# A change to a kernel

A Trainium2 kernel in raw Bass. Each change is traced through the code before it is run; then its result is given, and at the end why.

## The inputs

From the reference program:

~~~python
kernel_name = 'mk_xattn_ffn_d2_seqx_r4_b799e8'
~~~

The reference program's inputs, by name, type and shape:

~~~text
x: float32 [8, 256, 256]
ctx_1024: float32 [8, 256, 256]
mask_BxSxS2_bk1: bool [8, 256, 256]
L0_xattn_Wq: float32 [256, 256]
L0_xattn_bq: float32 [256]
L0_xattn_Wk: float32 [256, 256]
L0_xattn_bk: float32 [256]
L0_xattn_Wv: float32 [256, 256]
L0_xattn_bv: float32 [256]
L0_xattn_Wo: float32 [256, 256]
L0_xattn_bo: float32 [256]
L0_ffn_w_gate: float32 [704, 256]
L0_ffn_w_up: float32 [704, 256]
L0_ffn_w_down: float32 [256, 704]
L1_xattn_W_Q: float32 [256, 1024]
L1_xattn_W_K: float32 [256, 1024]
L1_xattn_W_V: float32 [256, 1024]
L1_xattn_W_O: float32 [1024, 256]
L1_ffn_w1: float32 [256, 1024]
L1_ffn_b1: float32 [1024]
L1_ffn_w2: float32 [1024, 256]
L1_ffn_b2: float32 [256]
~~~

## The kernel

This version passes the check below. Parts that the changes do not touch are left out, as marked.

~~~python
from contextlib import ExitStack
import concourse.bass as bass
from concourse import mybir
F32 = mybir.dt.float32
U8 = mybir.dt.uint8
I32 = mybir.dt.int32
ALU = mybir.AluOpType
ACT = mybir.ActivationFunctionType
AX_X = mybir.AxisListType.X
P = 128
BATCH, SEQ, DM = 8, 256, 256
GROUP = 512
TILES = GROUP // P
GROUPS = BATCH * SEQ // GROUP
KC = DM // P
HEADS = 16
DK0, DK1 = 16, 64
PAD0 = 32
QUADS = HEADS * PAD0 // P
PAIRS = HEADS * DK1 // P
UNITS = HEADS * (GROUP // SEQ)
FF0, FF1 = 704, 1024
FC0 = -(-FF0 // P)
FC1 = FF1 // P
BLOCK = 16
LN_EPS = 1e-5
CLIP = 1e-12
MASKED = -1.0e30
FIX = 1.5 * 2.0 ** 15
STEP = 0.25
KNOT = 1.5 * 2.0 ** 21
DOWN = STEP / 2 - 2.0 ** -9
EXPONENT = 0x7F800000
GRID = 1.5 * 2.0 ** 22
TIES_DOWN = 1.0 + 2.0 ** -21
PRING, TRING = 5, 3
LEAD = 3
GELUS = 5
AHEAD, BEHIND = 2, 2
FINISH_AT = range(8, 8 + 4 * TILES, 4)
VALUES_AT = (1, TILES)
HALF_FF = FF0 // 2
PIECE = 384
PIECES_FIRST, PIECE_EVERY = 6, 4
class Jobs:
    def __init__(self):
        self.turns = [0] * 8
        self.place = {}
    def add(self, key, bank):
        self.place[key] = (bank, self.turns[bank])
        self.turns[bank] += 1
class Pass:
    def __init__(self, jobs, ahead, again, turn):
        self.jobs, self.ahead, self.again, self.turn = jobs, ahead, again, turn
    def count(self, key, done):
        bank, n = self.jobs.place[key]
        return self.turn * self.again[bank] + (self.ahead[bank] + n + done)
def jobs_layer0(with_last_layer):
    jobs = Jobs()
    for m in range(QUADS):
        jobs.add(("k0", m), 4 + m)
    for t in range(TILES):
        jobs.add(("v0", t), t)
    for c in range(KC):
        jobs.add(("xT0", c), 6 + c)
    if with_last_layer:
        jobs_last_hidden(jobs)
    for m in range(QUADS):
        jobs.add(("q0", m), m)
    if with_last_layer:
        jobs_last_out(jobs)
    for i in range(UNITS):
        jobs.add(("s0", i), i % 4)
        jobs.add(("t0", i), 4 + i % 2)
    for q in range(QUADS):
        jobs.add(("pv0", q), 6 + q % 2)
    for q in range(QUADS):
        jobs.add(("sum0", q), q)
    for t in range(TILES):
        jobs.add(("o0", t), 4 + t)
    return jobs
def jobs_last_hidden(jobs):
    for c in range(KC):
        jobs.add(("xT3", c), 4 + c)
    for m in range(FC1):
        jobs.add(("f", m), m % 4)
def jobs_last_out(jobs):
    for t in range(TILES):
        jobs.add(("o2", t), 4 + t)
def jobs_weights(weight_jobs):
    jobs = Jobs()
    for n in range(len(weight_jobs)):
        jobs.add(("w", n), n % 8)
    return jobs
def jobs_middle():
    jobs = Jobs()
    for m in range(PAIRS):
        jobs.add(("k1", m), m)
    for c in range(KC):
        jobs.add(("xT1", c), 4 + c)
    for t in range(TILES + 2):
        if t < TILES:
            for n in range(4):
                jobs.add(("gu", t, n), n)
        if t in VALUES_AT:
            for n in range(2):
                jobs.add(("v1", VALUES_AT.index(t), n), (6, 0)[VALUES_AT.index(t)] + n)
        if 1 <= t <= TILES:
            for n in range(2):
                jobs.add(("hT", t - 1, n), 4 + n)
        if t >= 2:
            jobs.add(("d", t - 2), 6 + t % 2)
    for t in range(len(VALUES_AT), TILES):
        for n in range(2):
            jobs.add(("v1", t, n), (2 * t - 2 + n) % 4)
    for c in range(KC):
        jobs.add(("xT2", c), 4 + c)
    for m in range(PAIRS):
        jobs.add(("q1", m), (m + 2) % 8)
    for i in range(UNITS):
        jobs.add(("s1", i), i % 4)
        jobs.add(("t1", i), 4 + i % 2)
    for p in range(PAIRS):
        jobs.add(("pv1", p), 6 + p % 2)
    for t in range(TILES):
        jobs.add(("o1", t), t)
    return jobs
def jobs_last_layer():
    jobs = Jobs()
    jobs_last_hidden(jobs)
    jobs_last_out(jobs)
    return jobs
def unit0(i):
    return i // 8, i // 4 % 2, i % 4
def unit1(i):
    return i // 4, i // 2 % 2, i % 2
def xattn_ffn_twice(nc, x, ctxT, mask, wq0, bq0, wk0, bk0, wv0, bv0, wo0, wgate, wup, wdown,
                    wq1, wk1, wv1, wo1, w1, b1, w2, b2, ident, spread, out):
    up_blocks = [(w, r, c) for w in range(2) for r in range(FC0) for c in range(KC)]
    down_blocks = [(2, r, c) for r in range(KC) for c in range(FC0)]
    weight_blocks = up_blocks + down_blocks
    weight_jobs = [weight_blocks[n:n + 4] for n in range(0, len(weight_blocks), 4)]
    opening, weights, middle, crossing, closing = (
        jobs_layer0(False), jobs_weights(weight_jobs), jobs_middle(), jobs_layer0(True), jobs_last_layer())
    nothing = [0] * 8
    before_loop = [a + b for a, b in zip(opening.turns, weights.turns)]
    before_last = [a + b for a, b in zip(before_loop, middle.turns)]
    in_turn = [a + b for a, b in zip(middle.turns, crossing.turns)]
    def opening_pass():
        return Pass(opening, nothing, nothing, 0)
    def weights_pass():
        return Pass(weights, opening.turns, nothing, 0)
    def middle_pass(g):
        return Pass(middle, before_loop, in_turn, g)
    def crossing_pass(g):
        return Pass(crossing, before_last, in_turn, g)
    def closing_pass():
        return Pass(closing, before_last, in_turn, GROUPS - 1)
    with ExitStack() as ctx:
        def sb(name, shape, dt=F32):
            return ctx.enter_context(nc.sbuf_tensor(name, shape, dt))
        def sem(name):
            return ctx.enter_context(nc.semaphore(name))
        bank = [ctx.enter_context(nc.psum_tensor(f"bank{b}", [P, 512], F32)) for b in range(8)]
        wq0_s, wk0_s = sb("wq0_s", [P, KC, QUADS * P]), sb("wk0_s", [P, KC, QUADS * P])
        wv0_s, wo0_s = sb("wv0_s", [P, KC, DM]), sb("wo0_s", [P, QUADS, DM])
        wgu_s = sb("wgu_s", [P, KC, 2, FF0])
        wd_s = sb("wd_s", [P, FC0, DM])
        wq1_s, wk1_s, wv1_s = (sb(n, [P, KC, HEADS * DK1]) for n in ("wq1_s", "wk1_s", "wv1_s"))
        wo1_s = sb("wo1_s", [P, PAIRS, DM])
        w1_s, w2_s = sb("w1_s", [P, KC, FF1]), sb("w2_s", [P, FC1, DM])
        bq0_s, bk0_s, b1_s = sb("bq0_s", [P, QUADS]), sb("bk0_s", [P, QUADS]), sb("b1_s", [P, FC1])
        bv0_s, b2_s = sb("bv0_s", [P, DM]), sb("b2_s", [P, DM])
        ident_s, spread_s = sb("ident_s", [P, P]), sb("spread_s", [P, P])
        holder = sb("holder", [P, 1 + UNITS])
        minus_half = sb("minus_half", [P, TILES])
        gelu_bias = sb("gelu_bias", [P, 3])
        x_s, ctxT_s = sb("x_s", [P, TILES, DM]), sb("ctxT_s", [P, KC, GROUP])
        mask_s, maskbias = sb("mask_s", [P, 4, SEQ // 4], I32), sb("maskbias", [P, 4, SEQ])
        res_a, res_b = sb("res_a", [P, TILES, DM]), sb("res_b", [P, TILES, DM])
        xn, xnT = sb("xn", [P, TILES, DM]), sb("xnT", [P, KC, GROUP])
        ffn_out = sb("ffn_out", [P, TILES, DM])
        stats, moments = sb("stats", [P, TILES, 6]), sb("moments", [P, TILES, 2])
        var_eps, rstd = sb("var_eps", [P, TILES]), sb("rstd", [P, TILES])
        v0 = sb("v0", [P, TILES, HEADS, PAD0])
        big_q, big_k, big_v, big_c = (sb(n, [P, 8, GROUP]) for n in ("big_q", "big_k", "big_v", "big_c"))
        ring = sb("ring", [P, PRING + TRING, 2 * SEQ])
        row_max, row_sum, row_inv = (sb(n, [P, UNITS, 2]) for n in ("row_max", "row_sum", "row_inv"))
        block_max, scale, inv_scale = (sb(n, [P, TILES * DM // BLOCK]) for n in ("block_max", "scale", "inv_scale"))
        xn0 = res_a
        k0, q0 = big_k[:, 0:QUADS, :], big_k[:, QUADS:2 * QUADS, :]
        c0raw, c0 = big_c[:, 0:QUADS, :], big_c[:, QUADS:2 * QUADS, :]
        q1, k1, c1 = big_q, big_k, big_c
        v1 = big_v[:, :, :].rearrange("p (t n) c -> p t (n c)", t=TILES)
        hT = big_c[:, 0:FC0, :]
        yT = big_q
        gelu_buf = [big[:, 4 * n:4 * n + 4, :] for big, n in ((big_v, 0), (big_v, 1), (big_c, 0), (big_c, 1), (ring, 0))]
        xn0T = ring[:, 4:4 + KC, :]
        probs = [ring[:, n, :].rearrange("p (a k) -> p a k", a=2) for n in range(PRING)]
        probsT = [ring[:, PRING + n, :].rearrange("p (a q) -> p a q", a=2) for n in range(TRING)]
        flat_ring = ring[:, :, :].rearrange("p n c -> p (n c)")
        fp4_temps = flat_ring[:, 0:1024], flat_ring[:, 1024:2048]
        hid = [flat_ring[:, 2048 + n * FC0 * P:2048 + (n + 1) * FC0 * P] for n in range(2)]
        gate_raw = big_q[:, :, :].rearrange("p a b -> p (a b)")[:, 0:FC0 * DM].rearrange("p (r k) -> p r k", k=DM)
        up_raw = big_q[:, :, :].rearrange("p a b -> p (a b)")[:, FC0 * DM:2 * FC0 * DM].rearrange("p (r k) -> p r k", k=DM)
        down_raw = big_v[:, 0:3, :].rearrange("p a b -> p (a b)").rearrange("p (r k) -> p r k", r=KC)
        weight_pieces = [raw.rearrange("p r k -> p (r k)")[:, n:n + PIECE] for raw in (gate_raw, up_raw) for n in range(0, FC0 * DM, PIECE)]
        weight_pieces += [down_raw[:, r, n * HALF_FF:(n + 1) * HALF_FF] for r in range(KC) for n in range(2)]
        def piece(n):
            cols = weight_pieces[n].shape[-1]
            blocks, of = cols // BLOCK, n % 2 * (PIECE // BLOCK)
            return (weight_pieces[n].rearrange("p (b e) -> p b e", e=BLOCK), scale[:, of:of + blocks], inv_scale[:, of:of + blocks],
                    big_v[:, 3 + n % 2, 0:cols], big_v[:, 5 + n % 2, 0:cols])
        keys_loaded, values_loaded, queries_loaded = sem("keys_loaded"), sem("values_loaded"), sem("queries_loaded")
        rest_loaded, fp4_loaded, l1_loaded = sem("rest_loaded"), sem("fp4_loaded"), sem("l1_loaded")
        x_loaded, ctx_loaded, mask_loaded = sem("x_loaded"), sem("ctx_loaded"), sem("mask_loaded")
        stored, out_free = sem("stored"), sem("out_free")
        consts_set, fp4_cleared = sem("consts_set"), sem("fp4_cleared")
        bq0_scaled, wscale, wnormal, wstep, wquant = sem("bq0_scaled"), sem("wscale"), sem("wnormal"), sem("wstep"), sem("wquant")
        filled = [sem(f"filled{b}") for b in range(8)]
        drained = [sem(f"drained{b}") for b in range(8)]
        ln_stats, ln_moments, ln_var, ln_rstd, xn_ready = (sem(n) for n in ("ln_stats", "ln_moments", "ln_var", "ln_rstd", "xn_ready"))
        quant = sem("quant")
        max0, inv0, clipped0 = sem("max0"), sem("inv0"), sem("clipped0")
        bias_ready, exp1, inv1, norm1_dve, norm1_pool = (sem(n) for n in ("bias_ready", "exp1", "inv1", "norm1_dve", "norm1_pool"))
        silu_ready, hid_ready = sem("silu_ready"), sem("hid_ready")
        g_knot, g_line, g_low, g_high, g_relu, g_diff, y_ready = (sem(n) for n in ("g_knot", "g_line", "g_low", "g_high", "g_relu", "g_diff", "y_ready"))
        o_bias, o_round, out_ready = sem("o_bias"), sem("o_round"), sem("out_ready")
        def is_filled(at, key):
            return filled[at.jobs.place[key][0]], at.count(key, 1)
        def is_drained(at, key):
            return drained[at.jobs.place[key][0]], at.count(key, 1)
        def psum(at, key):
            return bank[at.jobs.place[key][0]]
        def fill(at, key):
            return filled[at.jobs.place[key][0]]
        def drain(at, key):
            return drained[at.jobs.place[key][0]]
        x_d = x.rearrange("(g t p) d -> g p t d", p=P, t=TILES)
        out_d = out.rearrange("(g t p) d -> g t p d", p=P, t=TILES)
        ctxT_d = ctxT.rearrange("(c p) (g n) -> g p c n", p=P, n=GROUP)
        mask_d = mask.rearrange("(g b) (a p) k -> g p (b a) k", b=2, p=P)
        block = ctx.enter_context(nc.Block())
        @block.sync
        def _(sp):
            def load_group(g):
                sp.dma_start(x_s[:], x_d[bass.ds(g, 1)].rearrange("a p t d -> p (a t) d")).then_inc(x_loaded, 16)
            def load_ctx(g):
                src = ctxT_d[bass.ds(g, 1)].rearrange("a p c n -> p (a c) n")
                sp.dma_start(ctxT_s[:], src).then_inc(ctx_loaded, 16)
            def load_mask(g):
                src = mask_d[bass.ds(g, 1)].rearrange("a p m k -> p (a m) k")
                sp.dma_start(mask_s[:], src).then_inc(mask_loaded, 16)
            def store_group(g):
                for t in range(TILES):
                    sp.wait_ge(out_ready, g * TILES + t + 1)
                    dst = out_d[bass.ds(g, 1), t].rearrange("a p d -> p (a d)")
                    sp.dma_start(dst, res_b[:, t, :]).then_inc(stored, 16)
                sp.wait_ge(stored, g * (16 * TILES) + 16 * TILES)
                sp.sem_inc(out_free, 1)
# ... lines 261 to 290 left out
            def ln_power(n):
                pool.wait_ge(ln_var, n + 1)
                pool.tensor_tensor(rstd[:], var_eps[:], minus_half[:], ALU.pow).then_inc(ln_rstd, 1)
            def mask_to_bias():
                pool.tensor_scalar(maskbias[:], mask_s[:].bitcast(U8), MASKED, None, ALU.mult).then_inc(bias_ready, 1)
            def normalize_second_heads(g):
                for i in range(UNITS):
                    if unit1(i)[2] == 1:
                        pool.wait_ge(inv1, g * UNITS + i + 1)
                        for a in range(2):
                            ins = pool.tensor_tensor(probs[i % PRING][:, a, :], probs[i % PRING][:, a, :],
                                                     row_inv[:, i, a:a + 1].to_broadcast([P, SEQ]), ALU.mult)
                        ins.then_inc(norm1_pool, 1)
            def gelu_difference(g, m, buf):
                pool.wait_ge(g_high, g * FC1 + m + 1)
                pool.tensor_tensor(buf[:, 2, :], buf[:, 3, :], buf[:, 2, :], ALU.subtract).then_inc(g_diff, 1)
            def gelu_finish(g, m, buf):
                pool.wait_ge(g_relu, g * FC1 + m + 1)
                pool.wait_ge(g_line, g * (3 * FC1) + 3 * m + 3)
                pool.tensor_tensor(yT[:, m, :], buf[:, 1, :], buf[:, 0, :], ALU.add).then_inc(y_ready, 1)
            def gelu(g):
                for m in range(FC1 + 1):
                    if m < FC1:
                        gelu_difference(g, m, gelu_buf[m % GELUS])
                    if m >= 1:
                        gelu_finish(g, m - 1, gelu_buf[(m - 1) % GELUS])
            def normalize_piece(n):
                src, sc, inv, val, pw = piece(n)
                pool.wait_ge(wscale, 4 * n + 4)
                pool.tensor_tensor(val.rearrange("p (b e) -> p b e", e=BLOCK), src, inv.unsqueeze(2).to_broadcast(list(src.shape)),
                                   ALU.mult).then_inc(wnormal, 1)
            def round_piece(n):
                src, sc, inv, val, pw = piece(n)
                pool.wait_ge(wstep, 2 * n + 2)
                pool.tensor_tensor(val, val, pw, ALU.add).then_inc(wquant, 1)
                pool.wait_ge(wquant, 3 * n + 1)
                pool.tensor_tensor(val, val, pw, ALU.subtract).then_inc(wquant, 1)
                pool.wait_ge(wquant, 3 * n + 2)
                pool.tensor_tensor(src, val.rearrange("p (b e) -> p b e", e=BLOCK), sc.unsqueeze(2).to_broadcast(list(src.shape)),
                                   ALU.mult).then_inc(wquant, 1)
# ... lines 331 to 355 left out
            def columns_first(w):
                return w.rearrange("(c p) n -> p c n", p=P)
# ... lines 358 to 381 left out
            def evacuate_xT(at, s, dst):
                for c in range(KC):
                    key = (f"xT{s}", c)
                    act.wait_ge(*is_filled(at, key))
                    act.activation(dst[:, c, :], psum(at, key)[:], ACT.Copy).then_inc(drain(at, key), 1)
            def evacuate_probsT(at, s, u):
                key = (f"t{s}", u)
                act.wait_ge(*is_filled(at, key))
                act.activation(probsT[u % TRING][:, :, :].rearrange("p a q -> p (a q)"), psum(at, key)[:], ACT.Copy).then_inc(drain(at, key), 1)
            def hidden(at, m, buf):
                act.wait_ge(*is_filled(at, ("f", m)))
                act.activation(buf[:, 0, :], psum(at, ("f", m))[:], ACT.Identity, bias=b1_s[:, m:m + 1]).then_inc(drain(at, ("f", m)), 1)
            def gelu_ends(g, m, buf):
                act.wait_ge(g_knot, g * (4 * FC1) + 4 * m + 4)
                act.activation(buf[:, 3, :], buf[:, 2, :], ACT.Gelu, bias=gelu_bias[:, 0:1]).then_inc(g_low, 1)
                act.wait_ge(g_low, g * FC1 + m + 1)
                act.activation(buf[:, 2, :], buf[:, 2, :], ACT.Gelu, bias=gelu_bias[:, 1:2]).then_inc(g_high, 1)
            def gelu_above(g, m, buf):
                act.activation(buf[:, 0, :], buf[:, 0, :], ACT.Relu, bias=gelu_bias[:, 2:3]).then_inc(g_relu, 1)
            def layer0_query(at, m):
                act.wait_ge(*is_filled(at, ("q0", m)))
                act.activation(q0[:, m, :], psum(at, ("q0", m))[:], ACT.Identity, bias=bq0_s[:, m:m + 1],
                               scale=float(DK0) ** -0.5).then_inc(drain(at, ("q0", m)), 1)
# ... lines 405 to 417 left out
            def layer0_inputs(at):
                for m in range(QUADS):
                    act.wait_ge(*is_filled(at, ("k0", m)))
                    act.activation(k0[:, m, :], psum(at, ("k0", m))[:], ACT.Identity, bias=bk0_s[:, m:m + 1]).then_inc(drain(at, ("k0", m)), 1)
                evacuate_xT(at, 0, xn0T)
# ... lines 423 to 437 left out
            def evacuate_values(at, t, n):
                key = ("v1", t, n)
                act.wait_ge(*is_filled(at, key))
                act.activation(v1[:, t, 512 * n:512 * (n + 1)], psum(at, key)[:], ACT.Copy).then_inc(drain(at, key), 1)
# ... lines 442 to 501 left out
        def _(dve):
            def blocks_of(ap, nb):
                return ap.rearrange("p (b e) -> p b e", b=nb)
# ... lines 505 to 543 left out
            def step_piece(n):
                src, sc, inv, val, pw = piece(n)
                dve.wait_ge(wnormal, n + 1)
                dve.tensor_scalar(pw.bitcast(I32), val.bitcast(I32), EXPONENT, None, ALU.bitwise_and).then_inc(wstep, 1)
                dve.wait_ge(wstep, 2 * n + 1)
                dve.tensor_scalar(pw, pw, 1.0, GRID, ALU.max, ALU.mult).then_inc(wstep, 1)
# ... lines 550 to 562 left out
            def add_residual(at, name, before, after):
                for t in range(TILES):
                    dve.wait_ge(*is_filled(at, (name, t)))
                    dve.tensor_tensor(after[:, t, :], psum(at, (name, t))[:, 0:DM], before[:, t, :], ALU.add).then_inc(drain(at, (name, t)), 1)
                for t in range(TILES):
                    dve.wait_ge(*is_drained(at, (name, t)))
# ... lines 569 to 596 left out
            def finish_tile(at, g, t):
                dve.wait_ge(*is_drained(at, ("o2", t)))
                dve.tensor_scalar(ffn_out[:, t, :], ffn_out[:, t, :], FIX, FIX, ALU.add, ALU.subtract).then_inc(o_round, 1)
                dve.wait_ge(o_round, g * TILES + t + 1)
                dve.tensor_tensor(res_b[:, t, :], ffn_out[:, t, :], res_b[:, t, :], ALU.add).then_inc(out_ready, 1)
            def layer0_values(at):
                for t in range(TILES):
                    dve.wait_ge(*is_filled(at, ("v0", t)))
                    dve.tensor_tensor(v0[:, t, :, 0:DK0], psum(at, ("v0", t))[:, 0:DM].rearrange("p (h d) -> p h d", d=DK0),
                                      bv0_s[:].rearrange("p (h d) -> p h d", d=DK0), ALU.add).then_inc(drain(at, ("v0", t)), 1)
            def layer0_heads(at, units, finished_group):
                g = finished_group
                for i in range(UNITS + 1):
# ... lines 610 to 622 left out
                    if g is None:
                        n = PIECES_FIRST + i // PIECE_EVERY
                        if i % PIECE_EVERY == 1 and n < len(weight_pieces):
                            scale_piece(n)
                        if i % PIECE_EVERY == 1 + PIECE_EVERY // 2 and n <= len(weight_pieces):
                            step_piece(n - 1)
                    elif i in FINISH_AT:
# ... lines 630 to 702 left out
            step_piece(0)
            for n in range(2, PIECES_FIRST):
                scale_piece(n)
                step_piece(n - 1)
# ... lines 707 to 723 left out
            def wait_free(at, key):
                value = at.count(key, 0)
                if not (isinstance(value, int) and value == 0):
                    pe.wait_ge(drained[at.jobs.place[key][0]], value)
            def product(at, key, dst, pairs):
                wait_free(at, key)
                for n, (lhsT, rhs) in enumerate(pairs):
                    ins = pe.matmul(dst, lhsT, rhs, start=(n == 0), stop=(n == len(pairs) - 1))
                ins.then_inc(fill(at, key), 1)
            def transpose_xn(at, s, src):
                for c in range(KC):
                    key = (f"xT{s}", c)
                    wait_free(at, key)
                    for t in range(TILES):
                        ins = pe.transpose(psum(at, key)[:, t * P:(t + 1) * P], src[:, t, c * P:(c + 1) * P], ident_s[:])
                    ins.then_inc(fill(at, key), 1)
            def transpose_probs(at, key, u):
                wait_free(at, key)
                for a in range(2):
                    for c in range(2):
                        ins = pe.transpose(psum(at, key)[:, c * SEQ + a * P:c * SEQ + (a + 1) * P],
                                           probs[u % PRING][:, a, c * P:(c + 1) * P], ident_s[:])
                ins.then_inc(fill(at, key), 1)
            def transpose_weights(at):
                pe.wait_ge(wquant, 3 * len(weight_pieces))
                for n, blocks in enumerate(weight_jobs):
                    key = ("w", n)
                    wait_free(at, key)
                    for j, (w, r, c) in enumerate(blocks):
                        raw = (gate_raw, up_raw, down_raw)[w]
                        ins = pe.transpose(psum(at, key)[:, j * P:(j + 1) * P], raw[:, r, c * P:(c + 1) * P], ident_s[:])
                    ins.then_inc(fill(at, key), 1)
            def last_hidden(at):
                transpose_xn(at, 3, xn)
                for c in range(KC):
                    pe.wait_ge(*is_drained(at, ("xT3", c)))
                for m in range(FC1):
                    product(at, ("f", m), psum(at, ("f", m))[:], [(w1_s[:, c, m * P:(m + 1) * P], xnT[:, c, :]) for c in range(KC)])
            def last_out(at, g):
                for t in range(TILES):
                    wait_free(at, ("o2", t))
                for m in range(FC1):
                    pe.wait_ge(y_ready, g * FC1 + m + 1)
                    for t in range(TILES):
                        key = ("o2", t)
                        ins = pe.matmul(psum(at, key)[:, 0:DM], yT[:, m, t * P:(t + 1) * P], w2_s[:, m, :], start=(m == 0), stop=(m == FC1 - 1))
                        if m == FC1 - 1:
                            ins.then_inc(fill(at, key), 1)
            def layer0_context(at):
                for m in range(QUADS):
                    product(at, ("k0", m), psum(at, ("k0", m))[:], [(wk0_s[:, c, m * P:(m + 1) * P], ctxT_s[:, c, :]) for c in range(KC)])
                for t in range(TILES):
                    product(at, ("v0", t), psum(at, ("v0", t))[:, 0:DM],
                            [(ctxT_s[:, c, t * P:(t + 1) * P], wv0_s[:, c, :]) for c in range(KC)])
            def layer0_queries(at):
                for c in range(KC):
                    pe.wait_ge(*is_drained(at, ("xT0", c)))
                for m in range(QUADS):
                    product(at, ("q0", m), psum(at, ("q0", m))[:], [(wq0_s[:, c, m * P:(m + 1) * P], xn0T[:, c, :]) for c in range(KC)])
# ... lines 783 to 819 left out
            def values(at, t):
                for n in range(2):
                    product(at, ("v1", t, n), psum(at, ("v1", t, n))[:],
                            [(ctxT_s[:, c, t * P:(t + 1) * P], wv1_s[:, c, 512 * n:512 * (n + 1)]) for c in range(KC)])
# ... lines 824 to 926 left out
def kernel(**inputs):
# ... lines 928 to 931 left out
    def head_columns(w):
        padded = np.zeros((w.shape[0], HEADS, PAD0), w.dtype)
        padded[:, :, 0:DK0] = w.reshape(w.shape[0], HEADS, DK0)
        return padded.reshape(w.shape[0], HEADS * PAD0)
    def as_columns(b):
        return b.reshape(-1, P).T
# ... lines 938 to 967 left out
    for name, a in arrays.items():
        arrays[name] = np.ascontiguousarray(a)
        args[name] = nc.dram_tensor(name, a.shape, mybir.dt.from_np(a.dtype), kind="ExternalInput").ap()
    args["out"] = nc.dram_tensor("out", (BATCH * SEQ, DM), F32, kind="ExternalOutput").ap()
# ... lines 972 to 975 left out
~~~

## The check

Each version is built for the chip and then run in the instruction-level simulator with its race detector on. The run must end, and the outputs must be finite and agree with the reference within bounds. A version can fail by a data race, a semaphore race, a deadlock, NaN or inf, wrong values, a read of memory that it has not written, or a refusal by the build. The simulator fills memory that was never written with NaN and refuses most reads of bytes that still belong to an earlier tile. The race detector takes semaphore waits and drains, with what follows from them, as order. Queue order serves between TensorE's matmuls and transposes, except in the row-tile case below; on another engine it does not order a compute instruction's write after an earlier compute instruction's read, whatever the distance. It also counts as data races, when nothing orders them, two engines on one PSUM bank and 32-partition quadrant, reads included; two matmuls from different row tiles of one tiling mode into one bank and quadrant; and two Pool instructions in which different Q7 cores both read or both write the same 16 partitions, the cores being counted from each operand's start partition. A wait on an engine's compute instruction covers its earlier compute instructions. Most reads of SBUF or PSUM bytes last written under another tensor's name are refused, padding included.

## Change 1, to the kernel above

~~~diff
--- before.py
+++ after.py
@@ -41,7 +41,7 @@
 VALUES_AT = (1, TILES)
 HALF_FF = FF0 // 2
 PIECE = 384
-PIECES_FIRST, PIECE_EVERY = 6, 4
+PIECES_FIRST, PIECE_EVERY = 6, 5
 class Jobs:
     def __init__(self):
         self.turns = [0] * 8
~~~

### Trace

1. The diff has one hunk. `PIECES_FIRST, PIECE_EVERY = 6, 4` becomes `6, 5`. No buffer, bank, shape or operand changes. The printed users are in `layer0_heads` on the Vector queue: the conditions that decide at which `i` `scale_piece(n)` and `step_piece(n - 1)` are emitted when `g is None`. The semaphores behind them are `wscale`, `wnormal`, `wstep` and `wquant`.

2. Number of pieces. FC0 = ceil(704/128) = 6, so FC0 * DM = 1536. `range(0, FC0 * DM, PIECE)` with PIECE 384 gives 4 pieces per raw, and two raws give 8. The down pieces are KC * 2 = 4. `len(weight_pieces)` is therefore 12, numbered 0 to 11.

3. Length of the loop. UNITS = 16 * (512 // 256) = 32, and `for i in range(UNITS + 1)` gives i = 0 to 32.

4. Emission before the change, as a baseline. `i % 4 == 1` with n = 6 + i // 4 gives scale 6, 7, 8, 9, 10, 11 at i = 1, 5, 9, 13, 17, 21; i = 25 has n = 12 and is refused by `n < len(weight_pieces)`. The step condition is `i % 4 == 3` and gives step 5 at i = 3, step 6 at i = 7, and so on to step 11 at i = 27, where n = 12 satisfies `n <= len(weight_pieces)`. At i = 31, n = 13 is refused. With steps 0 from `step_piece(0)` and 1 to 4 from `for n in range(2, PIECES_FIRST)`, each of the 12 pieces is stepped exactly once.

5. Scales after the change. `i % 5 == 1` gives i = 1, 6, 11, 16, 21, 26 with n = 6, 7, 8, 9, 10, 11; i = 31 has n = 12 and is refused. All six remaining scales are still emitted.

6. Steps after the change. 1 + 5 // 2 = 3, so the condition is `i % 5 == 3`:
   - i = 3: n = 6, step 5.
   - i = 8: n = 7, step 6.
   - i = 13: n = 8, step 7.
   - i = 18: n = 9, step 8.
   - i = 23: n = 10, step 9.
   - i = 28: n = 11, step 10.
   - The next match is i = 33, where n = 12 would give step 11.
   The loop ends at i = 32, so `step_piece(11)` is not emitted here.

7. Could step 11 be emitted somewhere else? Parts of `layer0_heads` and the Vector body after the first pieces are left out. The baseline in step 4 already emits step 11 in this loop. The waits use absolute counts such as `dve.wait_ge(wstep, 2 * n + 1)`, so the printed structure gives one step per piece. A further unconditional `step_piece(11)` would mask the pixel-and-grid value again after Pool has used it, in a program that passes. Nothing printed supplies a replacement, and the hunk adds none.

8. Correction of wording in step 7: what a second step would redo is the exponent mask of `val` into `pw` and its scaling by GRID. The argument is unchanged.

9. Consequence on Pool. Each `step_piece` increments `wstep` twice, once on the bitwise_and and once on the max/mult. Eleven steps leave it at 22. `round_piece(11)` starts with `pool.wait_ge(wstep, 2 * n + 2)`, which is 24, so it cannot pass. Its three `wquant` increments never happen, and `wquant` stays at most 3 * 11 = 33. The Pool call sites are left out. If Pool's schedule omitted `round_piece(11)` as well, `wquant` would still stop at 33.

10. Consequence on TensorE. `transpose_weights` opens with `pe.wait_ge(wquant, 3 * len(weight_pieces))`, which is 36. With 33 as the maximum this wait never ends. The `("w", n)` banks are never filled, so the weight evacuations and the middle pass cannot proceed, and neither the sync queue's output waits nor the block can finish.

11. Does the later placing open a race before that? The order on the Vector queue is the same: scale 6, step 5, scale 7, step 6, up to scale 11, step 10. `scale` and `inv_scale` alternate by `n % 2`, and `val` and `pw` by big_v slots 3/4 and 5/6. The waits in `scale_piece` are left out, but they come in the same relative order. Between pieces only attention work moves, and it uses its own bank and head semaphores. The printed lines show no new unordered pair.

12. Does the spacing alone close a cycle earlier? `step_piece(n)` waits for `wnormal` n + 1, which Pool gives after `wscale` 4n + 4 from an earlier Vector `scale_piece(n)`. For step 10 at i = 28 the scale was at i = 21, so producers still precede consumers.

13. Weighing. The missing `step_piece(11)` is certain on every schedule: `wstep` stops at 22 against a wait for 24, and `wquant` at 33 against a wait for 36. No wrong value reaches an output first, because the weight transposes never start. The forecast is a hang in the opening, with Pool and TensorE waiting for ever.

Verdict before the run: it deadlocks (chance of passing: 3 in 100).

### Result

The version deadlocked.

~~~text
DeadlockException: Deadlock detected!
simulate(): machine quiescent with 25 timeline(s) still parked — deadlock:
  core 0 I-2367: parked on SemWait { wait: SyncWait { sync_type: semaphore, id: 137, ant_name: Some("ln_rstd"), wait_mode: sem_ge_reg, wait_value: None, wait_reg: Some("DVE_tmp_2364") }, receive_overhead_ns: 7 }
  core 0 I-251: parked on SemWait { wait: SyncWait { sync_type: semaphore, id: 116, ant_name: Some("wstep"), wait_mode: sem_ge_imm, wait_value: Some(24), wait_reg: None }, receive_overhead_ns: 35 }
  core 0 I-4716: parked on SemWait { wait: SyncWait { sync_type: semaphore, id: 117, ant_name: Some("wquant"), wait_mode: sem_ge_imm, wait_value: Some(36), wait_reg: None }, receive_overhead_ns: 12 }
  core 0 I-7129: parked on SemWait { wait: SyncWait { sync_type: semaphore, id: 143, ant_name: Some("bias_ready"), wait_mode: sem_ge_reg, wait_value: None, wait_reg: Some("SP_tmp_77") }, receive_overhead_ns: 0 }
[cut]
~~~

## Trying a fix

Steps 6, 9 and 10 found it: I-251 is `round_piece(11)` waiting for `wstep` 24, and I-4716 is `transpose_weights` waiting for `wquant` 36. The repair must emit `step_piece(11)` by i = 32 while `PIECE_EVERY` stays 5; moving the step offset alone suffices.

~~~diff
--- before.py
+++ after.py
@@ -625,5 +625,5 @@
                         if i % PIECE_EVERY == 1 and n < len(weight_pieces):
                             scale_piece(n)
-                        if i % PIECE_EVERY == 1 + PIECE_EVERY // 2 and n <= len(weight_pieces):
+                        if i % PIECE_EVERY == PIECE_EVERY // 2 and n <= len(weight_pieces):
                             step_piece(n - 1)
                     elif i in FINISH_AT:
~~~

Steps 5 to 11 now fall at i = 2, 7, 12, 17, 22, 27 and 32, so `wstep` can reach 24 and `wquant` 36. Scales stay at i = 1 to 26, and the Vector order of pieces is unchanged: scale 6, step 5, and so on. The remaining risk is a second fault in the weight transposes or later, which never ran. The counts are absolute and no buffer moves, so that risk is small. Chance of passing: 93 in 100.

The patched version passed the check.

The pass confirms that moving the step offset supplies piece 11 at i = 32; the patched version was not run on a chip. It cures the fault, keeps spacing 5 and adds no wait; steps 5 to 10 come one trip sooner after their scales. "The repair must emit `step_piece(11)` by i = 32" is too strong: a `step_piece(11)` placed directly after the loop would supply the same increments.

## Why change 1 failed

The deciding rule comes from the code: a wait needs increments that some instruction issues. Before the change, spacing 4 brought the trailing step of the last piece to i = 27, well inside the loop of 33 trips; nothing else in the printed lines guarded it. A chip would hang too (not run), since no instruction supplies the missing increments.

The trace in hindsight. The forecast was right, and steps 6, 9 and 10 decided it. Step 1 places all printed users of the two constants in `layer0_heads`, but `for n in range(2, PIECES_FIRST)` lies outside it; `PIECES_FIRST` stays 6, so nothing there changes. Step 7 rested partly on a guess that the left-out lines hold no further `step_piece(11)`; the parked wait shows that none was reached before the Vector queue stopped. Step 9 left open whether Pool issues `round_piece(11)`; the same wait shows that it does. Step 11 relied on left-out waits of `scale_piece`. The patched version keeps that order of scales and steps and passed with the race detector on, which supports the step without testing the later placing of the steps.

To carry over. When the spacing of work interleaved into a fixed-length loop changes, run each modulo condition to the last trip and check that the final piece of every stage is still emitted, against the totals that other engines wait for.
